# A change to a kernel

A Trainium2 kernel in raw Bass. Each change is traced through the code before it is run; then its result is given, and at the end why.

## The inputs

From the reference program:

~~~python
kernel_name = 'mk_xattn_ffn_d1_seqx_r8_1b0d84'
~~~

The reference program's inputs, by name, type and shape:

~~~text
x: float32 [64, 64, 256]
ctx_2048: float32 [64, 64, 256]
mask_BxSx4224_bf0: bool [64, 64, 528]
L0_xattn_wq: float32 [256, 256]
L0_xattn_wk: float32 [256, 256]
L0_xattn_wv: float32 [256, 256]
L0_xattn_wo: float32 [256, 256]
L0_ffn_router_weight: float32 [32, 256]
L0_ffn_w_gate: float32 [32, 256, 96]
L0_ffn_w_up: float32 [32, 256, 96]
L0_ffn_w_down: float32 [32, 96, 256]
L0_ffn_sw_gate: float32 [256, 512]
L0_ffn_sw_up: float32 [256, 512]
L0_ffn_sw_down: float32 [512, 256]
L0_ffn_sgate_w: float32 [256, 1]
~~~

## The kernel

This version passes the check below. Parts that the changes do not touch are left out, as marked.

~~~python
from contextlib import ExitStack
import numpy as np
import concourse.bass as bass
from concourse import mybir
ALU = mybir.AluOpType
ACT = mybir.ActivationFunctionType
AXIS = mybir.AxisListType
F32 = mybir.dt.float32
F32R = mybir.dt.float32r
BF16 = mybir.dt.bfloat16
F16 = mybir.dt.float16
I32 = mybir.dt.int32
U32 = mybir.dt.uint32
P = 128
D = 256
DC = D // P
SEQ = 64
EXPERTS = 32
TOP = 4
F = 96
FS = 512
QUARTER = 32
EPS = 1e-5
SCALE = 1.0 / 16.0
ROW = D + 3 * TOP
RING = 6
BLOCK_SCATTERS = 2 * TOP
def build_xattn_moe(nc, x, ctx_t, wq_t, wk_t, wv, wo_t, router_t, w_gate_up, w_down,
                    sw_gate_up, sw_down, sent, returned, out):
    tokens = x.shape[0]
    tiles = tokens // P
    blocks = tiles // 2
    slot_tiles = (tokens * TOP + QUARTER * EXPERTS) // P
    whole_tiles = (tokens * TOP - (P - QUARTER) * EXPERTS) // P
    mixed_tiles = slot_tiles - whole_tiles
    columns = whole_tiles + 4 * mixed_tiles
    pairs = slot_tiles // 2
    groups = tokens // 512
    GT = 4
    FB = FS // P
    EARLY = 4
    SENT_A_STEP = 8
    SPLIT_FROM = 8
    HEADS = 4
# ... lines 45 to 50 stand in the diff
    x_v = x.rearrange("(t p) d -> p t d", p=P)
    ctx_t_v = ctx_t.rearrange("(c p) t -> p c t", p=P)
    out_v = out.rearrange("(t p) d -> p t d", p=P)
    sent_head = sent[0:EXPERTS * tokens].rearrange("(e r) w -> r e w", r=tokens)[0:P]
    returned_v = returned[P * slot_tiles:P * slot_tiles + tokens * TOP].rearrange("(t p k) d -> p t k d", p=P, k=TOP)
    with ExitStack() as stack:
        def sb(name, shape, dt=F32):
            return stack.enter_context(nc.sbuf_tensor(name, shape, dt))
        def sem(name):
            return stack.enter_context(nc.semaphore(name))
        def under(*parts):
            with ExitStack() as passing:
                return [passing.enter_context(nc.sbuf_tensor(name, [P, words], dt))
                        for name, words, dt in parts]
        def by_chunk(which, n=0):
            return which[:, n * DC * D:(n + 1) * DC * D].rearrange("p (c e) -> p c e", c=DC)
        def by_tile(which, n=0):
            return which[:, n * 2 * D:(n + 1) * 2 * D].rearrange("p (j d) -> p j d", j=2)
        resid = sb("resid", [P, tiles, D])
        (hnt_rounded,) = under(("hnt_rounded", DC * tokens, F32R))
        hnt = sb("hnt", [P, DC, tokens])
        hn_hi = sb("hn_hi", [P, DC, GT * P], F32R)
        w_gu = sb("w_gu", [P, DC, EXPERTS, 2 * F])
        (ws_rounded,) = under(("ws_rounded", DC * 2 * FS, F32R))
        ws_gu = sb("ws_gu", [P, DC, 2 * FS])
        ws_hi = sb("ws_hi", [P, DC, 2 * FS], F32R)
        ws_d = sb("ws_d", [P, FB, D])
# ... lines 78 to 87 left out
        picked = [arena[:, 2048 * n:2048 * n + 2048].rearrange("p (t k d) -> p t k d", t=2, k=TOP)
                  for n in range(YR)]
# ... lines 90 to 150 left out
        before = sb("before", [P, P], F16)
# ... lines 152 to 187 left out
        from_view, new_view = b_p[:, 0:columns], b_p[:, columns:2 * columns]
        gt_banks = (b_t, b_p)
        gu_views = [bank[:, 0:4 * F].rearrange("p (s f) -> p s f", s=2) for bank in (b_q, b_o)]
        down_banks = (b_k, b_y)
        act_banks = (b_v, b_s)
        gate_banks, up_banks, sum_banks = (b_q, b_s), (b_v, b_k), (b_y, b_o)
        last_banks = (b_y, b_v, b_o, b_q)
        LAST_ORDER = ((0, 0), (0, 2), (1, 0), (1, 2), (0, 1), (0, 3), (1, 1), (1, 3),
                      *((f, t) for t in range(GT) for f in range(2, FB)))
        drain_gates, drain_ups, drain_sums = (b_k, b_t), (b_v, b_s), (b_o, b_q)
        S = {n: sem(n) for n in (
            "consts", "dve_consts", "no_rows", "shared_w", "expert_w", "down_w",
            "x_stats", "x_moments", "log_ready", "rstd_ready", "xn_ready", "xnt_psum", "xnt_ready", "xnt_lo_ready",
            "w_hi_ready", "w_lo_ready", "wvo_psum", "ctxt_hi_ready", "ctxt_lo_ready", "c_psum", "c_ready",
            "q_psum", "qt_ready", "k_psum", "kt_ready", "v_psum", "v_ready",
            "scores_psum", "negmax_ready", "probs_ready", "probst_psum", "probst_ready",
            "o_psum", "rinv_ready", "attended",
            "h_stats_s", "h_moments_s", "hn_ready", "hnt_psum", "hnt_ready",
            "logits_psum", "logits_ready", "numbered", "named_ready", "breath", "top_val_ready", "top_idx_ready",
            "top_diff_ready", "top_exp_ready", "top_sum_ready", "top_inv_ready", "weights_ready",
            "onehot_ready", "chosen_ready", "taken_ready", "pos_psum", "pos_read", "slot_ready",
            "count_psum", "ends_psum", "table_psum", "route_dve", "route_act", "tables_ready",
            "turned_psum", "gt_ready", "worked_psum", "gate_e_ready", "act_e_ready",
            "act_et_ready", "down_ready",
            "gu_copied", "rounded", "ws_hi_ready", "ws_lo_ready", "hn_hi_ready", "hn_lo_ready", "dn_copied_act", "dn_copied_dve",
            "meant_ready", "meant_both_ready", "back_to_ready", "back_ready",
            "sg_psum", "su_psum", "silu_ready", "shared_act", "shared_psum", "unit_psum", "shared_added",
            "pick_step", "first_gates", "fold_step", "out_done")}
        w_in = [sem(f"{w}_in") for w in ("wq", "wk", "wv", "wo", "router")]
        x_in = [sem(f"x_in{u}") for u in range(2)]
        ctxt_in = [sem(f"ctxt_in{u}") for u in range(2)]
        rows_sent = [sem(f"rows_sent{u}") for u in range(RING)]
        tile_in = [sem(f"tile_in{u}") for u in range(RING)]
        down_sent = [sem(f"down_sent{u}") for u in range(DOWNS)]
        picked_in = [sem(f"picked_in{u}") for u in range(YR)]
        AMID, BEHIND = groups, EARLY
        POOL_CONSTS = 16
        IDENT_MADE = 5
        WARMING = 16
        GATED = 2 * GT
        DVE_CONSTS = 2
        MARK = {"padded": 7, "ends": 11, "from": 30, "gate_den": 32}
        def wait(eng, name, count):
            if count > 0:
                eng.wait_ge(S[name], count)
        def drained(n):
            return range(2 * (n - blocks), 2 * (n - blocks) + 2)
        def hnt_bank(n):
            return b_q if n < blocks else b_y
        def there(b):
            return 0 <= b < blocks
        def tile_of(t):
            return resid[:, t, :]
        def group_of(which, g):
            return which[:, :, GT * P * g:GT * P * g + GT * P]
        def hi_of(g):
            if g == 1:
                return hn_hi_drain
            if g == EARLY + 2:
                return logits_rounded[:, :].rearrange("p (c t) -> p c t", c=DC)
            return group_of(hn_lo_all, EARLY - 1) if g in (EARLY, EARLY + 3) else hn_hi[:, :, :]
        def hi_free(g):
            return {0: 0, 1: 0, 2: FB, EARLY: FB * EARLY, EARLY + 2: 0, EARLY + 3: FB * (EARLY + 1)}.get(g, FB * g if g < EARLY else FB * (g - 1))
        def unit_after(pair):
            return None
        def mixed(pair):
            return (pair - FIRST_MIXED) % 2 == 0 and 0 <= (pair - FIRST_MIXED) // 2 < mixed_tiles
        def mixed_until(pair):
            return min(max((pair - FIRST_MIXED) // 2 + 1, 0), mixed_tiles)
        def column_of(pair):
            return 2 * pair + 3 * mixed_until(pair - 1)
# ... lines 259 to 265 stand in the diff
            return slice(QUARTER * q, QUARTER * q + QUARTER)
        def sums_until(g):
            return g - (1 if g > AMID else 0)
        TURNS = ((0, 0, 0, 2), (1, 1, 1, 2), (1, 1, 1, 2), (1, 1, 1, 1))
        assert len(TURNS) == groups - BEHIND and sum(map(sum, TURNS)) == tiles // 2
        def weighed_by(g, f):
            done = sum(map(sum, TURNS[:max(g - BEHIND, 0)]))
            return done + (sum(TURNS[g - BEHIND][:f + 1]) if g >= BEHIND else 0)
        def load_weight(eng, n):
            w, src = list(zip((*w_att, wr[:, :, :]), (wq_t, wk_t, wv, wo_t, router_t)))[n]
            eng.dma_start(w, src.rearrange("(c p) e -> p c e", p=P)).then_inc(w_in[n], 16)
        block = stack.enter_context(nc.Block())
        @block.sync
        def _(sp):
            def load_x(b):
                u, n = b % 2, b // 2
                if n > 0:
                    sp.wait_ge(x_in[u], 16 * n)
                sp.dma_start(resid[:, 2 * b:2 * b + 2, :], x_v[:, 2 * b:2 * b + 2, :]) \
                    .then_inc(x_in[u], 16)
            def load_ctx_t(b):
                wait(sp, "scores_psum", b - 1)
                wait(sp, "ctxt_lo_ready", b - 1)
                sp.dma_start(ctxt_sb[b % 2], ctx_t_v[:, :, 256 * b:256 * b + 256]) \
                    .then_inc(ctxt_in[b % 2], 16)
            def load_expert(e):
                sp.dma_start(w_gu[:, :, e, :], w_gate_up[:, :, e, :]).then_inc(S["expert_w"], 16)
            load_x(0)
            load_weight(sp, 2)
            load_x(1)
            load_weight(sp, 1)
            for n in range(-2, blocks):
# ... lines 298 to 301 left out
                if 0 <= n < HEADS:
                    if n == 0:
                        sp.wait_ge(S["consts"], POOL_CONSTS)
                    e = EXPERTS // HEADS
                    sp.dma_start(sent_head[:, e * n:e * n + e, :],
                                 no_row.unsqueeze(1).broadcast_to([P, e, ROW])).then_inc(S["no_rows"], 16)
                if n in (3, 4):
                    c = n - 3
                    sp.dma_start(ws_gu[:, c, :], sw_gate_up[:, c, :]).then_inc(S["shared_w"], 16)
                if n == 5:
                    sp.dma_start(ws_d[:, :, :], sw_down).then_inc(S["shared_w"], 16)
                if n == -1:
                    load_x(3)
                if n >= 0:
                    for part, made in enumerate(("q_psum", "k_psum", "v_psum")):
                        wait(sp, made, min(n + 2, blocks))
                        e = 3 * (n - HEADS - 1) + part
                        if 0 <= e < EXPERTS:
                            load_expert(e)
                    if there(n + 4):
                        wait(sp, "scores_psum", n + 2)
                        load_x(n + 4)
            for e in range(3 * (blocks - HEADS - 1), EXPERTS):
                load_expert(e)
            sp.wait_ge(S["o_psum"], blocks)
            sp.wait_ge(S["su_psum"], 2 * FB)
            sp.dma_start(w_dn, w_down).then_inc(S["down_w"], 16)
            sp.wait_ge(S["tables_ready"], 5)
            for u in range(RING):
                sp.wait_ge(rows_sent[u], 16 * BLOCK_SCATTERS * len(range(u, blocks, RING)))
            for pair in range(pairs):
                u = pair % RING
                first, size = column_of(pair), QUARTER if mixed(pair) else P
                _, at = nc.values_load_multi_w_load_instructions(
                    tile_row[0:1, first:first + (5 if mixed(pair) else 2)], engines=[mybir.EngineType.SP],
                    min_val=0, max_val=EXPERTS * tokens - size,
                    skip_runtime_bounds_check_because="a tile's first row is a row of an expert's "
                                                      "region, at most its count less a tile on")
                wait(sp, "turned_psum", pair - RING + 1)
                wait(sp, "back_ready", (pair - RING) // 2 + 1)
                for q in range(P // size):
                    sp.dma_start(loaded[size * q:size * q + size, u, 0, :].bitcast(F32), sent[bass.ds(at[q], size), :]) \
                        .then_inc(tile_in[u], 16)
                sp.dma_start(loaded[:, u, 1, :].bitcast(F32), sent[bass.ds(at[P // size], P), :]).then_inc(tile_in[u], 16)
            sp.wait_ge(S["worked_psum"], worked(pairs - 1))
            for u in range(DOWNS):
# ... lines 348 to 355 stand in the diff
                sp.dma_start(out_v[:, t, :], tile_of(t)).then_inc(S["out_done"], 16)
            sp.wait_ge(S["out_done"], 16 * (groups - 1 + GT))
        @block.gpsimd
        def _(pool):
            c = S["consts"]
            pool.memset(ident[:, :], 0.0).then_inc(c, 1)
            pool.memset(before[:, :], 1.0).then_inc(c, 1)
            pool.memset(upto[:, :], 1.0).then_inc(c, 1)
            pool.memset(no_row, 0.0).then_inc(c, 1)
            pool.wait_ge(c, 4)
            pool.affine_select(out=ident[:, :], in_=ident[:, :], compare_op=ALU.not_equal, fill=1.0,
                               base=0, pattern=[[-1, P]], channel_multiplier=1).then_inc(c, 1)
            pool.affine_select(out=before[:, :], in_=before[:, :], compare_op=ALU.is_ge, fill=0.0,
                               base=-1, pattern=[[1, P]], channel_multiplier=-1).then_inc(c, 1)
            pool.affine_select(out=upto[:, :], in_=upto[:, :], compare_op=ALU.is_ge, fill=0.0,
                               base=0, pattern=[[1, EXPERTS]], channel_multiplier=-1).then_inc(c, 1)
            pool.iota(iota_e[:, :], [[1, EXPERTS]], base=0, channel_multiplier=0,
                      allow_small_or_imprecise_dtypes=True).then_inc(c, 1)
            pool.iota(place_no[:, :, :], [[P * TOP, tiles], [1, TOP]], base=P * slot_tiles, channel_multiplier=TOP,
                      allow_small_or_imprecise_dtypes=True).then_inc(c, 1)
            pool.iota(taken[0][:, 0, :], [[tokens // P, EXPERTS]], base=0, channel_multiplier=0,
                      allow_small_or_imprecise_dtypes=True).then_inc(c, 1)
            pool.memset(ones_h[:, :], 1.0).then_inc(c, 1)
            pool.iota(slot_no[:, :], [[P, slot_tiles]], base=0, channel_multiplier=1,
                      allow_small_or_imprecise_dtypes=True).then_inc(c, 1)
            pool.iota(region[:, :], [[0, 1]], base=0, channel_multiplier=tokens,
# ... lines 382 to 421 left out
            for pair in range(pairs):
# ... lines 423 to 432 left out
        def _(act):
# ... lines 434 to 452 left out
            def drain_silu(part):
                wait(act, "sg_psum", part + 1)
                act.activation(act_t[:, part % FB, :], drain_gates[part % 2][:, :], ACT.Silu) \
                    .then_inc(S["silu_ready"], 1)
            def split_ws_hi(n):
                if n == 0:
                    act.wait_ge(S["shared_w"], 16 * (DC + 1))
                piece = slice(FS * (n % 2), FS * (n % 2) + FS)
# ... lines 461 to 499 left out
            for n in range(-1, blocks + 4):
# ... lines 501 to 559 left out
                if 0 <= n - blocks < FB:
                    if n - blocks == 2:
                        wait(act, "shared_psum", 1)
                    for part in drained(n):
                        drain_silu(part)
# ... lines 565 to 585 left out
            def experts_to_copy(pair):
                first = column_of(pair)
                more = 7 if mixed(pair + 2) else 0
                _, values = nc.values_load_multi_w_load_instructions(
                    tile_expert[0:1, first:first + 4 + more], engines=[mybir.EngineType.Activation],
                    min_val=0, max_val=EXPERTS - 1,
                    skip_runtime_bounds_check_because="a tile's first row over the rows of a region "
                                                      "is the number of an expert")
                copied_e[pair], copied_e[pair + 2] = values[0:4], values[7:11]
            def copy_gate_up(pair, first=0, end=4):
                if pair == FIRST_MIXED:
                    act.wait_ge(S["su_psum"], FB * (EARLY - 1))
                    act.wait_ge(S["expert_w"], 16 * EXPERTS)
                wait(act, "worked_psum", pair - 1 if pair > FIRST_MIXED else 0)
# ... lines 600 to 605 left out
            for g in range(2, EARLY):
                for f in range(FB):
                    shared_silu(g, f)
                    if g == EARLY - 1 and f == 0:
                        act.wait_ge(S["tables_ready"], 9)
                        experts_to_copy(FIRST_MIXED)
                    if g == EARLY - 1 and f in (1, 2):
                        copy_gate_up(FIRST_MIXED, 2 * f - 2, 2 * f)
# ... lines 614 to 616 left out
            def expert_gt(pair):
                wait(act, "worked_psum", pair - 1)
                wait(act, "turned_psum", pair + 1)
                act.copy(gt[pair % 2].rearrange("p s c q -> p (s c q)"), gt_banks[pair % 2][:, :]) \
                    .then_inc(S["gt_ready"], 1)
            def expert_silu(pair):
                wait(act, "turned_psum", turned(pair - 2) if pair > 1 else 0)
                wait(act, "worked_psum", pair + 1)
                act.activation(act_e[pair % 2], gu_views[pair % 2][:, :, 0:F], ACT.Silu) \
                    .then_inc(S["gate_e_ready"], 1)
            def copy_down(pair):
                if pair == FIRST_MIXED:
                    act.wait_ge(S["down_w"], 16)
                wait(act, "worked_psum", worked(pair - 2) if pair > FIRST_MIXED else 0)
                for q in (2, 3):
                    last = act.copy(dn_copy[:, q, :], w_dn[:, bass.ds(copied_e[pair][q], 1), :]
                                    .rearrange("f e d -> f (e d)"))
                last.then_inc(S["dn_copied_act"], 1)
            act.wait_ge(S["tables_ready"], 9)
            expert_gt(0)
            expert_gt(1)
            for pair in range(pairs):
                expert_silu(pair)
                if mixed(pair + 2) and pair + 2 > FIRST_MIXED:
                    copy_gate_up(pair + 2)
                if pair + 2 < pairs:
# ... lines 643 to 650 stand in the diff
                    act.activation(act_t[:, k // 2, :], b_s[:, :], ACT.Silu).then_inc(S["silu_ready"], 1)
            def store(g):
                act.wait_ge(S["pick_step"], GT // 2 * (g + 1))
                act.wait_ge(S["shared_added"], GT * (g + 1))
                act.dma_start(out_v[:, GT * g:GT * (g + 1), :], resid[:, GT * g:GT * (g + 1), :]) \
                    .then_inc(S["out_done"], 16)
            stored = 0
            for g in range(BEHIND, groups):
                for f in range(FB):
                    shared_silu(g, f)
                    if g == BEHIND and f == FB - 1:
                        split_hn_hi(EARLY + 3)
                    if f == FB - 2:
                        while stored < min(g, weighed_by(g - 1, FB - 1) // 2):
                            store(stored)
                            stored += 1
            while stored < groups - 1:
                store(stored)
                stored += 1
        @block.tensor
        def _(pe):
            pe.wait_ge(S["consts"], IDENT_MADE)
            def warm(times):
                for n in range(times):
                    pe.transpose(b_y[:, P * (n % 4):P * (n % 4) + P], ident[:, :], ident[:, :])
            warm(WARMING)
            pe.wait_ge(S["consts"], POOL_CONSTS)
            pe.wait_ge(S["dve_consts"], DVE_CONSTS)
            def three_products(out_view, column, stationary, moving, late_sem=None, count=0):
                terms = [(0, 0), (0, 1), (1, 0)] if column else [(0, 0), (1, 0), (0, 1)]
                for n, (s_part, m_part) in enumerate(terms):
# ... lines 682 to 687 left out
            def shared_products(g, f, bank, first_column, done):
# ... lines 689 to 694 left out
                last = three_products(bank[:, :], False,
                                      lambda part, c: (ws_hi, ws_lo)[part][:, c, at:at + P],
                                      lambda part, c: (hi_of(g), group_of(hn_lo_all, g))[part][:, c, :],
# ... lines 698 to 743 left out
            def projection(b, n, bank, name):
# ... lines 745 to 748 left out
                for m in range(DC):
                    last = three_products(bank[:, 256 * m:256 * m + 256], False,
                                          lambda part, c: w[part][:, c, P * m:P * m + P],
                                          lambda part, c: (xnt_hi, xnt_lo)[part][:, c, :],
                                          "xnt_lo_ready", b + 1)
                last.then_inc(S[name], 1)
            for n in range(-1, blocks + 4):
                if there(n - 1):
# ... lines 757 to 761 left out
                    for j in range(2):
                        last = three_products(
                            b_y[:, 256 * j:256 * j + 256], True,
                            lambda part, c: (ctxt_hi, ctxt_lo)[part][:, c, P * j:P * j + P],
                            lambda part, c: (w_hi[3], w_lo[3])[part][:, c, :],
# ... lines 767 to 771 left out
                if 0 <= n - blocks < FB:
# ... lines 773 to 777 left out
                    for part in drained(n):
                        wait(pe, "silu_ready", part - 1)
                        shared_products(part // FB, part % FB, drain_gates[part % 2], 0, "sg_psum")
# ... lines 781 to 791 left out
                if there(n):
# ... lines 793 to 795 left out
                    for j in range(2):
                        last = three_products(
                            b_v[:, 256 * j:256 * j + 256], True,
                            lambda part, c: (xnt_hi, xnt_lo)[part][:, c, P * j:P * j + P],
                            lambda part, c: (w_hi[2], w_lo[2])[part][:, c, :])
# ... lines 801 to 814 left out
                if 0 <= n - blocks < FB:
                    wait(pe, "v_ready", blocks)
                    wait(pe, "probs_ready", blocks)
                    for part in drained(n):
                        wait(pe, "shared_act", part - 1)
                        shared_products(part // FB, part % FB, drain_ups[part % 2], FS, "su_psum")
# ... lines 821 to 852 left out
                if there(n - 1):
# ... lines 854 to 861 left out
                    for j in range(2):
                        for h in range(2):
                            part = slice(SEQ * h, SEQ * h + SEQ)
                            last = pe.matmul(b_o[part, 256 * j:256 * j + 256], probst[:, j, part],
# ... lines 866 to 903 left out
            def expert_transpose(pair, signalled=False):
# ... lines 905 to 912 left out
                if signalled:
                    last.then_inc(S["turned_psum"], 1)
            def first_transposes():
                pe.wait_ge(S["tables_ready"], 10)
                expert_transpose(0, signalled=True)
                expert_transpose(1, signalled=True)
# ... lines 919 to 933 left out
            def experts_of(pair):
                first = column_of(pair) + (4 if mixed(pair) else 0)
                _, values = nc.values_load_multi_w_load_instructions(
                    tile_expert[0:1, first:first + (1 if mixed(pair) else 2)], engines=[mybir.EngineType.PE],
# ... lines 938 to 941 left out
            def expert_up(pair, e, signalled=False):
                wait(pe, "gt_ready", pair + 1)
                wait(pe, "act_e_ready", pair - 1)
                view, rows_t = gu_views[pair % 2], gt[pair % 2]
                for s in (1, 0):
                    if s == 0 and mixed(pair):
                        wait(pe, "gu_copied", mixed_until(pair))
                    for c in range(DC):
                        if s == 0 and mixed(pair):
                            for q in range(4):
                                last = pe.matmul(view[quarter(q), 0, :], rows_t[:, 0, c, quarter(q)],
                                                 gu_copy[:, q, c, :], start=(c == 0), stop=(c == DC - 1),
                                                 tile_position=(0, QUARTER * q))
                        else:
                            last = pe.matmul(view[:, s, :], rows_t[:, s, c, :],
                                             w_gu[:, c, bass.ds(e[s - 2 + len(e)], 1), :]
                                             .rearrange("p e f -> p (e f)"),
                                             start=(c == 0), stop=(c == DC - 1))
                if signalled:
                    last.then_inc(S["worked_psum"], 1)
# ... lines 962 to 968 left out
            def expert_down(pair, e):
                wait(pe, "down_ready", pair - 1)
                wait(pe, "act_et_ready", pair + 1)
                bank, act = down_banks[pair % 2], act_et[pair % 3]
                if mixed(pair):
                    wait(pe, "dn_copied_act", mixed_until(pair))
                    wait(pe, "dn_copied_dve", mixed_until(pair))
                for s in range(2):
                    if s == 0 and mixed(pair):
                        for q in range(4):
                            pe.matmul(bank[quarter(q), 0:D], act[:, 0, quarter(q)], dn_copy[:, q, :],
                                      start=True, stop=True, tile_position=(0, QUARTER * q))
                    else:
                        last = pe.matmul(bank[:, D * s:D * s + D], act[:, s, :],
                                         w_dn[:, bass.ds(e[s - 2 + len(e)], 1), :].rearrange("p e d -> p (e d)"),
                                         start=True, stop=True)
                last.then_inc(S["worked_psum"], 1)
            def shared_unit(k):
                g, f, t = AMID, k // 2, k - 2 * FB
                if t >= 0:
                    wait(pe, "shared_act", FB * g + FB)
                    wait(pe, "shared_added", GT * g + t)
                    for f in range(FB):
                        last = pe.matmul(b_s[:, 0:256], act_t[:, f, P * t:P * t + P], ws_d[:, f, :],
                                         start=(f == 0), stop=(f == FB - 1))
                    last.then_inc(S["unit_psum"], 1)
                elif k % 2 == 0:
                    wait(pe, "shared_psum", g)
                    wait(pe, "silu_ready", FB * g + f)
                    wait(pe, "shared_act", FB * g + f)
                    shared_products(g, f, b_s, 0, "sg_psum")
                else:
                    wait(pe, "silu_ready", FB * g + f + 1)
                    shared_products(g, f, b_s, FS, "su_psum")
            e = [experts_of(0), experts_of(1)]
            expert_up(0, e[0], signalled=True)
            for pair in range(pairs):
                ahead = pair + 2 < pairs
                if ahead:
                    e.append(experts_of(pair + 2))
                    expert_transpose(pair + 2, signalled=pair == 0)
                if pair == 0:
                    pe.wait_ge(S["shared_added"], GT * EARLY)
# ... lines 1012 to 1024 stand in the diff
            wait(pe, "act_et_ready", pairs)
            shared_gate(BEHIND, 1)
            expert_down(pairs - 1, e[pairs - 1])
            shared_up(BEHIND, 0)
            pe.wait_ge(S["down_ready"], pairs - 1)
            shared_up(BEHIND, 1)
            pe.wait_ge(S["down_ready"], pairs)
            for g in range(BEHIND, groups):
                for f in range(2 if g == BEHIND else 0, FB):
                    shared_gate_up(g, f)
                if g < groups - 1:
                    shared_down(g)
                else:
                    last_down(g)
        @block.vector
        def _(dve):
            dve.memset(one[:, :], 1.0).then_inc(S["dve_consts"], 1)
            dve.memset(eps[:, :], EPS).then_inc(S["dve_consts"], 1)
            def row_stats(b, st, st_sem):
                for j in range(2):
                    last = dve.bn_stats(st[:, j, :], tile_of(2 * b + j))
                last.then_inc(S[st_sem], 1)
            def row_moments(b, st, st_sem, mo, mo_sem):
                wait(dve, st_sem, b + 1)
                for j in range(2):
                    last = dve.bn_aggr(mo[:, j, :], st[:, j, :])
# ... lines 1051 to 1067 left out
            def split_ws_lo(n):
                wait(dve, "ws_hi_ready", n + 1)
                piece = slice(FS * (n % 2), FS * (n % 2) + FS)
# ... lines 1071 to 1082 left out
            def drain_mul(part):
                wait(dve, "silu_ready", part + 1)
                wait(dve, "su_psum", part + 1)
                place = act_t[:, part % FB, :]
                dve.tensor_tensor(place, drain_ups[part % 2][:, :], place, ALU.mult) \
                    .then_inc(S["shared_act"], 1)
            def drain_add(g):
                wait(dve, "shared_psum", g + 1)
                wait(dve, "first_gates", 3)
                for t in range(GT):
                    tile = tile_of(GT * g + t)
                    dve.scalar_tensor_tensor(
                        tile, drain_sums[t // 2][:, 256 * (t % 2):256 * (t % 2) + 256],
                        shared_gate[:, GT * g + t:GT * g + t + 1], tile, ALU.mult, ALU.add) \
                        .then_inc(S["shared_added"], 1)
            def shared_add(g):
                wait(dve, "shared_psum", sums_until(g) + 1)
                for t in range(GT):
# ... lines 1101 to 1105 left out
                    dve.scalar_tensor_tensor(
                        tile, view,
                        shared_gate[:, GT * g + t:GT * g + t + 1], tile, ALU.mult, ALU.add) \
                        .then_inc(S["shared_added"], 1)
            def weights_sum(b):
                wait(dve, "top_exp_ready", b + 1)
                wait(dve, "weights_ready", b)
                dve.tensor_reduce(top_sum[:, b % 2, :], top_exp[:, b % 2, :, :], AXIS.X,
                                  ALU.add).then_inc(S["top_sum_ready"], 1)
# ... lines 1115 to 1123 left out
            for n in range(-2, blocks + 5):
# ... lines 1125 to 1152 left out
                if n == blocks + 1:
                    wait(dve, "first_gates", 1)
                    dve.tensor_scalar(gate_den[:, 0:GATED], gate_den[:, 0:GATED], 1.0, None, ALU.add) \
# ... lines 1156 to 1187 left out
                if there(n - 2):
# ... lines 1189 to 1191 left out
                    for j in range(2):
                        tile = tile_of(2 * b + j)
                        last = dve.scalar_tensor_tensor(tile, b_o[:, 256 * j:256 * j + 256],
                                                        rinv[b % 4][:, j:j + 1], tile, ALU.mult, ALU.add)
                    last.then_inc(S["attended"], 1)
                if there(n - 5):
                    b = n - 5
                    wait(dve, "pos_read", b + 1)
                    with nc.allow_low_precision(reason="one whole number and zeros"):
                        dve.tensor_reduce(slot[:, 2 * b:2 * b + 2, :], slot_prod[:, :, :, :], AXIS.X,
                                          ALU.add).then_inc(S["slot_ready"], 1)
# ... lines 1203 to 1234 left out
                if there(n - 4):
                    b = n - 4
                    wait(dve, "onehot_ready", b + 1)
                    with nc.allow_low_precision(reason="sums of 0 and 1, exact in float16"):
                        dve.tensor_reduce(chosen[b % 2][:, :, :],
                                          onehot[:, :, :, :].rearrange("p t k e -> p t e k"),
                                          AXIS.X, ALU.add).then_inc(S["chosen_ready"], 1)
# ... lines 1242 to 1246 left out
                if there(n - 4):
# ... lines 1248 to 1250 left out
                    dve.tensor_tensor(taken[b % 2][:, 1, :], taken[b % 2][:, 0, :],
                                      chosen[b % 2][:, 0, :], ALU.add).then_inc(S["taken_ready"], 1)
                    wait(dve, "taken_ready", 2 * b + 1)
                    dve.tensor_tensor(taken[(b + 1) % 2][:, 0, :], taken[b % 2][:, 1, :],
                                      chosen[b % 2][:, 1, :], ALU.add).then_inc(S["taken_ready"], 1)
# ... lines 1256 to 1263 left out
                if 0 <= n - blocks < FB:
                    for part in drained(n):
                        drain_mul(part)
# ... lines 1267 to 1276 left out
            n = made_by(dve.tensor_scalar(count_ci[:, :], count_view, region[:, :], float(QUARTER - 1),
                                          ALU.subtract, ALU.add))
# ... lines 1279 to 1292 left out
            wide, narrow = slice(0, whole_tiles), slice(whole_tiles, columns)
# ... lines 1294 to 1300 left out
            n = made_by(dve.tensor_tensor(ends_c[:, 1:2], ends_c[:, 1:2], total_view, ALU.add), "ends")
# ... lines 1302 to 1323 left out
            made_by(dve.scalar_tensor_tensor(tile_new, tile_at, shift_c[:, 0:1], tile_no,
                                             ALU.add, ALU.subtract))
            n = made_by(dve.scalar_tensor_tensor(mixed_new[:, narrow], mixed_at[:, narrow], shift_c[:, 1:2],
                                                 tile_no[:, narrow], ALU.add, ALU.subtract))
            after(n)
            made_by(dve.tensor_tensor(mixed_at[:, narrow], mixed_at[:, narrow], mixed_here[:, narrow], ALU.mult))
            made_by(dve.scalar_tensor_tensor(tile_new[:, wide], tile_new[:, wide], float(P),
                                             tile_here[:, wide], ALU.add, ALU.mult))
            made_by(dve.scalar_tensor_tensor(tile_new[:, narrow], tile_new[:, narrow], float(QUARTER),
                                             tile_here[:, narrow], ALU.add, ALU.mult))
            n = made_by(dve.scalar_tensor_tensor(mixed_new[:, narrow], mixed_new[:, narrow], float(QUARTER),
                                                 mixed_here[:, narrow], ALU.add, ALU.mult))
            after(n)
            made_by(dve.tensor_tensor(tile_from[:, narrow], tile_from[:, narrow], mixed_at[:, narrow], ALU.add))
            made_by(dve.tensor_tensor(tile_new[:, narrow], tile_new[:, narrow], mixed_new[:, narrow], ALU.add),
# ... lines 1339 to 1345 left out
            middle = slice(LEAD, LEAD + 3 * mixed_tiles)
# ... lines 1347 to 1355 left out
            for q in range(4):
                last = dve.tensor_scalar(lanes_mixed[quarter(q), :], lanes_after[quarter(q), :],
                                         float(QUARTER * q - F), None, ALU.add)
# ... lines 1359 to 1365 left out
            dve.tensor_scalar(tile_named, expert_of, 1.0, None, ALU.add) \
# ... lines 1367 to 1383 left out
            late = slice(GATED, tiles)
            n = made_by(dve.tensor_scalar(gate_den[:, late], gate_den[:, late], 1.0, None, ALU.add))
# ... lines 1386 to 1407 left out
            def expert_down_copy(pair):
                u = pair % DOWNS
                if pair >= DOWNS:
                    dve.wait_ge(down_sent[u], 32 * (pair // DOWNS))
                wait(dve, "worked_psum", worked(pair))
                wait(dve, "back_to_ready", pair // 2 + 1)
                for s in range(2):
                    last = dve.tensor_scalar(down_e[u][:, s, :], down_banks[pair % 2][:, D * s:D * s + D],
                                             back_to[:, pair // 2 % 4, 2 * (pair % 2) + s, 0:1], None, ALU.mult)
                last.then_inc(S["down_ready"], 1)
            def back_of(half, step):
# ... lines 1419 to 1436 left out
                if step == 2:
                    wait(dve, "meant_both_ready", half + 1)
                    dve.tensor_reduce(back_to[:, half % 4, :, :], meant_both[:, :, :, :], AXIS.X, ALU.add) \
# ... lines 1440 to 1443 left out
                                      slot_no[:, first:first + 4], ALU.max) \
                        .then_inc(S["back_ready"], 1)
            def unit_add(t):
                wait(dve, "unit_psum", t + 1)
                tile = tile_of(GT * AMID + t)
                dve.scalar_tensor_tensor(tile, b_s[:, 0:256], shared_gate[:, GT * AMID + t:GT * AMID + t + 1],
                                         tile, ALU.mult, ALU.add).then_inc(S["shared_added"], 1)
            copied_e = {}
            def experts_to_copy(pair):
                first = column_of(pair)
                more = 7 if mixed(pair + 2) else 0
                _, values = nc.values_load_multi_w_load_instructions(
                    tile_expert[0:1, first:first + 2 + more], engines=[mybir.EngineType.DVE],
                    min_val=0, max_val=EXPERTS - 1,
                    skip_runtime_bounds_check_because="a tile's first row over the rows of a region "
                                                      "is the number of an expert")
                copied_e[pair], copied_e[pair + 2] = values[0:2], values[7:9]
            def copy_down(pair):
                if pair == FIRST_MIXED:
                    dve.wait_ge(S["down_w"], 16)
                wait(dve, "worked_psum", worked(pair - 2) if pair > FIRST_MIXED else 0)
                for q in (0, 1):
                    last = dve.tensor_copy(dn_copy[:, q, :], w_dn[:, bass.ds(copied_e[pair][q], 1), :]
                                           .rearrange("f e d -> f (e d)"))
                last.then_inc(S["dn_copied_dve"], 1)
            for pair in range(pairs):
# ... lines 1470 to 1477 stand in the diff
                    expert_act_copy(pair - 1)
# ... lines 1479 to 1488 stand in the diff
                    wait(dve, "silu_ready", FB * AMID + f + 1)
                    wait(dve, "su_psum", FB * AMID + f + 1)
                    dve.tensor_tensor(act_t[:, f, :], b_s[:, :], act_t[:, f, :], ALU.mult) \
# ... lines 1492 to 1514 stand in the diff
                    shared_mul(g, f)
                    while weighed < weighed_by(g, f):
                        fold(weighed, g)
                        weighed += 1
                wait(dve, "pick_step", weighed)
                shared_add(g)
                if g == BEHIND:
                    split_hn_lo(EARLY + 3)
_OUT = ((64, 64, 256), "float32")
def kernel(x, ctx_2048, mask_BxSx4224_bf0, L0_xattn_wq, L0_xattn_wk, L0_xattn_wv, L0_xattn_wo,
           L0_ffn_router_weight, L0_ffn_w_gate, L0_ffn_w_up, L0_ffn_w_down, L0_ffn_sw_gate,
           L0_ffn_sw_up, L0_ffn_sw_down, L0_ffn_sgate_w):
    import concourse.bacc as bacc
    from concourse.bass_utils import run_bass_kernel_spmd
    def laid(a):
        return np.ascontiguousarray(a)
    width = x.shape[-1]
    xs = np.asarray(x).reshape(-1, width)
    cs = np.asarray(ctx_2048).reshape(-1, width)
    experts, _, f = L0_ffn_w_gate.shape
    gu = np.concatenate([np.asarray(L0_ffn_w_gate), np.asarray(L0_ffn_w_up)], axis=2)
    sgu = np.concatenate([np.asarray(L0_ffn_sw_gate), np.asarray(L0_ffn_sw_up)], axis=1)
    arrays = {
        "x": laid(xs),
        "ctx_t": laid(cs.T),
        "wq_t": laid(np.asarray(L0_xattn_wq).T),
# ... lines 1541 to 1560 left out
~~~

## The check

Each version is built for the chip and then run in the instruction-level simulator with its race detector on. The run must end, and the outputs must be finite and agree with the reference within bounds. A version can fail by a data race, a semaphore race, a deadlock, NaN or inf, wrong values, a read of memory that it has not written, or a refusal by the build. The simulator fills memory that was never written with NaN and refuses most reads of bytes that still belong to an earlier tile.

## Change 1, to the kernel above

~~~diff
--- before.py
+++ after.py
@@ -45,6 +45,7 @@
     DOWNS = 4
     YR = 4
     FIRST_MIXED = 3
+    HALVED = 2
     LEAD = 2 * FIRST_MIXED
     assert blocks >= RING and pairs % 4 == 0 and tokens * TOP == tiles * P * TOP
     assert whole_tiles == LEAD + 3 * mixed_tiles + 2 and EARLY * 512 >= 4 * 2 * DC * F
@@ -259,7 +260,7 @@
         def turned(pair):
             return pair + 4
         def worked(pair):
-            return pair + 5 if pair >= 0 else 0
+            return pair + 4 if pair >= 0 else 0
         def tile_loads(pair):
             return sum(5 if mixed(p) else 2 for p in range(pair % RING, pair + 1, RING))
         def quarter(q):
@@ -348,8 +349,13 @@
                 sp.wait_ge(down_sent[u], 32 * (pairs // DOWNS))
             for i in range(tiles // 2):
                 wait(sp, "pick_step", i - YR + 1)
-                sp.dma_start(picked[i % YR], returned_v[:, 2 * i:2 * i + 2, :, :]) \
-                    .then_inc(picked_in[i % YR], 16)
+                if i < HALVED:
+                    for j in range(2):
+                        sp.dma_start(picked[i % YR][:, j, :, :], returned_v[:, 2 * i + j, :, :]) \
+                            .then_inc(picked_in[i % YR], 16)
+                else:
+                    sp.dma_start(picked[i % YR], returned_v[:, 2 * i:2 * i + 2, :, :]) \
+                        .then_inc(picked_in[i % YR], 16)
             sp.wait_ge(S["pick_step"], tiles // 2)
             for t in range(tiles - GT, tiles):
                 sp.wait_ge(S["shared_added"], t + 1)
@@ -643,8 +649,8 @@
                     expert_gt(pair + 2)
                 if mixed(pair + 3) and pair > 0 and (pair + 3 - FIRST_MIXED) % 4 == 0:
                     experts_to_copy(pair + 3)
-                if mixed(pair - 2):
-                    copy_down(pair - 2)
+                if mixed(pair - 1):
+                    copy_down(pair - 1)
                 k = unit_after(pair - 1)
                 if k is not None and k < 2 * FB and k % 2 == 0:
                     wait(act, "sg_psum", FB * AMID + k // 2 + 1)
@@ -1012,13 +1018,12 @@
                 if pair > 0:
                     expert_act_transpose(pair - 1)
                 if pair + 1 < pairs:
-                    expert_up(pair + 1, e[pair + 1], signalled=pair <= 2)
-                if pair > 2:
-                    expert_down(pair - 3, e[pair - 3])
+                    expert_up(pair + 1, e[pair + 1], signalled=pair <= 1)
+                if pair > 1:
+                    expert_down(pair - 2, e[pair - 2])
                 if unit_after(pair) is not None:
                     shared_unit(unit_after(pair))
             expert_act_transpose(pairs - 1)
-            expert_down(pairs - 3, e[pairs - 3])
             pe.wait_ge(S["shared_added"], GT * BEHIND)
             shared_gate(BEHIND, 0)
             expert_down(pairs - 2, e[pairs - 2])
@@ -1470,8 +1475,8 @@
                 expert_act(pair)
                 if pair % 2 == 0:
                     back_of(pair // 2, 0)
-                if pair > 3:
-                    expert_down_copy(pair - 4)
+                if pair > 2:
+                    expert_down_copy(pair - 3)
                 if pair % 2 == 0:
                     back_of(pair // 2, 1)
                 if pair > 0:
@@ -1479,10 +1484,10 @@
                 if pair % 2 == 0:
                     back_of(pair // 2, 2)
                     back_of(pair // 2, 3)
-                if mixed(pair - 2):
-                    if (pair - 2 - FIRST_MIXED) % 4 == 0:
-                        experts_to_copy(pair - 2)
-                    copy_down(pair - 2)
+                if mixed(pair - 1):
+                    if (pair - 1 - FIRST_MIXED) % 4 == 0:
+                        experts_to_copy(pair - 1)
+                    copy_down(pair - 1)
                 k = unit_after(pair - 1)
                 if k is not None and k < 2 * FB and k % 2 == 1:
                     f = k // 2
@@ -1492,23 +1497,29 @@
                         .then_inc(S["shared_act"], 1)
                 if k is not None and k >= 2 * FB:
                     unit_add(k - 2 * FB)
-            expert_down_copy(pairs - 4)
+            expert_down_copy(pairs - 3)
             expert_act_copy(pairs - 1)
-            expert_down_copy(pairs - 3)
             expert_down_copy(pairs - 2)
             expert_down_copy(pairs - 1)
+            def picks(i, n):
+                return i // YR + 1 + (n if i < HALVED else 1 if i % YR < HALVED else 0)
             def fold(i, g):
                 wait(dve, "shared_added", GT * g)
-                dve.wait_ge(picked_in[i % YR], 16 * (i // YR + 1))
-                rows_t = picked[i % YR]
-                dve.tensor_tensor(rows_t[:, :, 0:2, :], rows_t[:, :, 0:2, :], rows_t[:, :, 2:4, :], ALU.add) \
-                    .then_inc(S["fold_step"], 1)
-                wait(dve, "fold_step", 2 * i + 1)
-                dve.tensor_tensor(rows_t[:, :, 0, :], rows_t[:, :, 0, :], rows_t[:, :, 1, :], ALU.add) \
-                    .then_inc(S["fold_step"], 1)
-                wait(dve, "fold_step", 2 * i + 2)
-                both = resid[:, 2 * i:2 * i + 2, :]
-                dve.tensor_tensor(both, both, rows_t[:, :, 0, :], ALU.add).then_inc(S["pick_step"], 1)
+                u = i % YR
+                parts = [slice(0, 1), slice(1, 2)] if i < HALVED else [slice(0, 2)]
+                for n, part in enumerate(parts):
+                    dve.wait_ge(picked_in[u], 16 * picks(i, n))
+                    rows_t = picked[u][:, part]
+                    steps = 2 * (i + min(i, HALVED) + n)
+                    dve.tensor_tensor(rows_t[:, :, 0:2, :], rows_t[:, :, 0:2, :], rows_t[:, :, 2:4, :], ALU.add) \
+                        .then_inc(S["fold_step"], 1)
+                    wait(dve, "fold_step", steps + 1)
+                    dve.tensor_tensor(rows_t[:, :, 0, :], rows_t[:, :, 0, :], rows_t[:, :, 1, :], ALU.add) \
+                        .then_inc(S["fold_step"], 1)
+                    wait(dve, "fold_step", steps + 2)
+                    both = resid[:, 2 * i + part.start:2 * i + part.stop, :]
+                    last = dve.tensor_tensor(both, both, rows_t[:, :, 0, :], ALU.add)
+                last.then_inc(S["pick_step"], 1)
             weighed = 0
             for g in range(BEHIND, groups):
                 for f in range(FB):
~~~

### Trace

1. Hunks in order.
   - `HALVED = 2` is a new constant.
   - `worked(pair)` becomes `pair + 4`. It is a threshold on `worked_psum`.
   - SP: for `i < HALVED`, the load of `picked[i % YR]` becomes two DMAs of one tile each, both incrementing `picked_in[i % YR]` by 16.
   - ACT: `copy_down` moves from `pair - 2` to `pair - 1` (`dn_copy`, `dn_copied_act`).
   - PE: `expert_up` is signalled for `pair <= 1`, `expert_down(pair - 2)` replaces `pair - 3`, and one trailing down is removed (banks `b_k`, `b_y`).
   - DVE: `expert_down_copy(pair - 3)` replaces `pair - 4`, `copy_down(pair - 1)` replaces `pair - 2`, and the tail is shortened.
   - DVE `fold`: a new `picks`, halves for `i < 2`, and new `fold_step` numbers.

2. `worked_psum` count. `expert_up(0, ..., signalled=True)` gives 1. Iteration 0 gives up 1 = 2, and iteration 1 gives up 2 = 3. Iteration 2 runs up 3 unsignalled, then down 0 = 4. So down n stands at n + 4, which is `worked(n)`. Middle trip: iteration p ends at count p + 2, after up p+1 and down p-2. `expert_silu(p+1)` waits p + 2, so its gate and up product is covered. Last trip: iteration pairs-1 has no up and does down pairs-3. The tail does pairs-2 and pairs-1, for a total of 3 + pairs. SP waits `worked(pairs - 1)` = pairs + 3. The totals agree, and the removed trailing call is the one now made in the loop.

3. Can the shorter pipeline deadlock? PE iteration p runs down p-2, which waits `down_ready` p-3 and `act_et_ready` p-1. DVE iteration p-1 does `expert_down_copy(p - 4)`, bringing `down_ready` to p-3, and `expert_act_copy(p - 2)`, bringing `act_et_ready` to p-1. That DVE copy waits for down p-4, made in PE iteration p-2. DVE iteration p copies p-3, made in PE iteration p-1. Each wait points to an earlier trip, so no cycle shows. The bodies of `expert_act` and `expert_act_copy` are left out.

4. Mixed pairs, `FIRST_MIXED = 3`: pairs 3, 5, 7 and on. PE runs down 3 in iteration 5 and waits `dn_copied_act` and `dn_copied_dve` at 1. ACT and DVE now make `copy_down(3)` in iteration 4. Pair 5 is copied in iteration 6, waiting `worked(3)` = 7, which is down 3, the last reader of `dn_copy`. That is PE iteration 5, so it is reachable and closes the overwrite. On DVE, iteration 4 calls `experts_to_copy(3)`, since (4-1-3)%4 = 0, which fills entries 3 and 5. Entry 5 is used in iteration 6, and entry 7 is loaded in iteration 8. On ACT, `experts_to_copy(FIRST_MIXED)` fills 3 and 5 beforehand, and iteration 4 loads 7 and 9. No index is missing.

5. PSUM banks. Down p uses `down_banks[p % 2]`. Its wait on `down_ready` p-1 means copies 0 to p-2 are done, including the previous user of that bank. In the tail, `shared_up(BEHIND, 1)` comes after `down_ready` pairs-1, which covers pair pairs-2 in `b_k`. `pe.wait_ge(S["down_ready"], pairs)` covers `b_y` before the sums. `copy_gate_up(pair)` waits count pair-1, which by step 2 includes up pair-2, the last reader of `gu_copy`. `expert_gt` has the same threshold, and it still proves up pair-2.

6. DVE tail order: `expert_down_copy(pairs - 3)`, `expert_act_copy(pairs - 1)`, then copies pairs-2 and pairs-1. PE's down pairs-2 needs `down_ready` pairs-3 and `act_et_ready` pairs-1, both met by loop trips. Down pairs-1 needs pairs-2 and pairs, met by the first two tail calls. `expert_down_copy(pairs - 3)` needs down pairs-3, which is in the PE loop. The tail progresses. `back_to` for half h is made in iteration 2h, and the copy of pair p now runs in iteration p+3, still later.

7. `fold` numbers. For i=0 the `steps` are 0 and 2, for i=1 they are 4 and 6, and for i=2, 2*(2+2) = 8. Each part adds two, so `fold_step` is consistent. `picks(4, 0)` = 1+1+1 = 3, or 48: two halves plus one whole load. `picks(2, 0)` = 1, or 16. The totals agree. Slice `picked[u][:, part]` keeps four dimensions, so shapes match `resid[:, 2*i + part.start:2*i + part.stop, :]`. Only the last addition raises `pick_step`. The earlier half's addition precedes it on the same DVE queue, which the Trainium skill calls strict FIFO.

8. Which increments can meet the first wait of `fold(0, g)`? SP, for i = 0, issues

   `sp.dma_start(picked[i % YR][:, j, :, :], returned_v[:, 2 * i + j, :, :]).then_inc(picked_in[i % YR], 16)`

   for j = 0 and j = 1. The only wait is `wait(sp, "pick_step", i - YR + 1)`, whose count is -3 and so is skipped; nothing stands between j = 0 and j = 1. Both DMAs are in flight on `picked_in[0]`. DVE then does `dve.wait_ge(picked_in[u], 16 * picks(i, n))` with n = 0, which is 16, and reads `picked[0][:, 0:1]`.

9. Does issue from the one SP queue make the first 16 belong to j = 0? The Trainium skill's DMA page says a DMA's completion is counted per participating engine, that completion is not FIFO per issuing engine, and that with two DMAs in flight on one semaphore a wait for the first's count can pass before the first has landed. Here 128 partitions spread each half over 16 engines. Ten increments from j = 0 and six from j = 1 also make 16, with part of tile 0 not landed. So the wait of 16 can be met by different increments.

10. Is that closed elsewhere? `wait(dve, "shared_added", GT * g)` concerns `resid`, not these loads. `load_x` has `sp.wait_ge(x_in[u], 16 * n)` before reusing its semaphore; no such line stands here. `tile_in` also carries several DMAs, and its waits are left out, though `tile_loads` sums whole pairs. For n = 1 the threshold is 32, the full total, and is sound. i = 1 on `picked_in[1]` repeats the fault at 16. For i = 4, SP waits `pick_step` 1, which follows both halves, so 48 is unambiguous.

11. Weighing. The pipeline shortening, bank reuse and counts hold on the printed lines. The fault is the intermediate wait of 16 on a semaphore that two unordered DMAs raise. A read of tile 0's bytes before they land would follow from the same cause, but the ambiguous wait itself exists on every schedule and is met first. The forecast is a semaphore race on `picked_in[0]`.

Verdict before the run: it fails with a semaphore race (chance of passing: 6 in 100).

### Result

The version failed with a semaphore race.

~~~text
SemaphoreRace: DVE (I-16113) waits for semaphore $219 picked_in0 >= 16, which can be met by SP (I-2059) (incremented it to 16) and also by SP (I-2060) (incremented it to 32): on hardware the wait may pass after either.
~~~

## Trying a fix

Steps 8 and 9 found it: I-16113 is the wait of 16 on `picked_in0`, and I-2059 and I-2060 are likely SP's two half loads. `picked_in[1]` has the same fault. Each second half needs its own semaphore, which keeps both halves in flight, unlike a wait on SP.

~~~diff
--- before.py
+++ after.py
@@ -222,4 +222,5 @@
         down_sent = [sem(f"down_sent{u}") for u in range(DOWNS)]
         picked_in = [sem(f"picked_in{u}") for u in range(YR)]
+        half_in = [sem(f"half_in{u}") for u in range(HALVED)]
         AMID, BEHIND = groups, EARLY
         POOL_CONSTS = 16
@@ -353,5 +354,5 @@
                     for j in range(2):
                         sp.dma_start(picked[i % YR][:, j, :, :], returned_v[:, 2 * i + j, :, :]) \
-                            .then_inc(picked_in[i % YR], 16)
+                            .then_inc((picked_in, half_in)[j][i % YR], 16)
                 else:
                     sp.dma_start(picked[i % YR], returned_v[:, 2 * i:2 * i + 2, :, :]) \
@@ -1502,6 +1503,4 @@
             expert_down_copy(pairs - 2)
             expert_down_copy(pairs - 1)
-            def picks(i, n):
-                return i // YR + 1 + (n if i < HALVED else 1 if i % YR < HALVED else 0)
             def fold(i, g):
                 wait(dve, "shared_added", GT * g)
@@ -1509,5 +1508,5 @@
                 parts = [slice(0, 1), slice(1, 2)] if i < HALVED else [slice(0, 2)]
                 for n, part in enumerate(parts):
-                    dve.wait_ge(picked_in[u], 16 * picks(i, n))
+                    dve.wait_ge((picked_in, half_in)[n][u], 16 * (i // YR + 1))
                     rows_t = picked[u][:, part]
                     steps = 2 * (i + min(i, HALVED) + n)
~~~

Each `half_in` semaphore gets one load and one wait of 16. `picked_in` again gets one increment of 16 per load, and the load for i = 4 follows `pick_step` 1, so its threshold of 32 is unambiguous. Two more semaphores are taken; the message numbers `picked_in0` 219, which leaves likely room under 256. The remaining risk is a second fault in the shortened expert pipeline, whose bodies are partly left out, though its printed counts agree. Chance of passing: 87 in 100.

The patched version passed the check.

The run confirms that the patched version passes the check with the halved loads and the shortened pipeline kept; it was not run on a chip. The patch cures the fault for both slots: each half has its own semaphore, and both stay in flight. It gives up no overlap, only two more semaphores. The forecast's likely room under 256 held in the build. No other printed place needs the same mend.

## Why change 1 failed

The deciding rule is the Trainium skill's DMA page: completion is not FIFO per issuing engine, and of two DMAs in flight on one semaphore, the later one's engine completions can fill the count awaited for the first.

Before the change each slot had one load per turn, and `wait(sp, "pick_step", i - YR + 1)` held the next load on that slot until the fold of the previous one was done.

A chip could be harmed too: that page reports stale data observed on trn2 from this pattern.

The trace in hindsight. Steps 8 and 9 decided it, and both hold.

Step 3 leaned on `expert_act` and `expert_act_copy`, whose bodies are left out, and step 10 left `tile_in` open because its waits are left out. The patched version keeps the shortened pipeline and passes, so the check finds no deadlock or race there. Step 10's claim that `i = 1` repeats the fault on `picked_in[1]` is not named by the message, but the same lines support it, and the patch gives that slot a second semaphore too.

To carry over. When one DMA is split into parts so that a consumer can start on the first, check whether an intermediate count is waited on a semaphore that both in-flight parts raise; issue order on the queue does not say which part filled it.
